# A change to a kernel

A Trainium2 kernel in raw Bass. Each change is traced through the code before it is run; then its result is given, and at the end why.

## The inputs

From the reference program:

~~~python
kernel_name = 'mk_cond_resid_d4_seqx_r4_9261a8'
~~~

The reference program's inputs, by name, type and shape:

~~~text
x: float32 [8, 256, 256]
cond_1024: float32 [8, 256]
L0_cond_W_z: float32 [256, 256]
L0_cond_U_z: float32 [256, 256]
L0_cond_C_z: float32 [256, 256]
L0_cond_b_z: float32 [256]
L0_cond_W_r: float32 [256, 256]
L0_cond_U_r: float32 [256, 256]
L0_cond_C_r: float32 [256, 256]
L0_cond_b_r: float32 [256]
L0_cond_W: float32 [256, 256]
L0_cond_U: float32 [256, 256]
L0_cond_C: float32 [256, 256]
L0_cond_b: float32 [256]
L1_cond_W_f: float32 [256, 256]
L1_cond_b_f: float32 [256]
L1_cond_W_i: float32 [256, 256]
L1_cond_b_i: float32 [256]
L1_cond_W_h: float32 [256, 256]
L1_cond_b_h: float32 [256]
L2_cond_Wk: float32 [256, 768]
L2_cond_Wr: float32 [256, 768]
L3_cond_gate_w: float32 [768, 4]
L3_cond_gate_b: float32 [4]
L3_cond_time_w: float32 [256, 8]
L3_cond_time_b: float32 [8]
L3_cond_ew1: float32 [4, 256, 1024]
L3_cond_eb1: float32 [4, 1024]
L3_cond_ew2: float32 [4, 1024, 256]
L3_cond_eb2: float32 [4, 256]
L3_cond_sw1: float32 [256, 1024]
L3_cond_sb1: float32 [1024]
L3_cond_sw2: float32 [1024, 256]
L3_cond_sb2: float32 [256]
~~~

## The kernel

This version passes the check below. Parts that the changes do not touch are left out, as marked.

~~~python
from contextlib import ExitStack
import concourse.bass as bass
from concourse import mybir
F32 = mybir.dt.float32
F16 = mybir.dt.float16
ACT = mybir.ActivationFunctionType
ALU = mybir.AluOpType
AX_X = mybir.AxisListType.X
P = 128
B, T, D = 8, 256, 256
K = D // P
TOK = B * T
SPLIT_SCALE = 64.0
UNSCALE = 1.0 / SPLIT_SCALE
EPS = 1e-8
E = 4
HID = 1024
FC = HID // P
TS = 16
TC = TS * B
N_TILES = T // TS
LAST_UP = TS - 2
MAX_BLOCKS = -(-(E + 1) * FC // (LAST_UP + 1))
CH = 8
CC = CH * B
PAIR = 2 * CH
LAST_UP = TS - 2
NT = 512
N_LOADS = TOK // NT
L_HEAD = T // 3
L_PROPRIO = T - 2 * L_HEAD
CUTS = [0, *sorted((L_HEAD % TS, 2 * L_HEAD % TS)), TS]
HEAD, WRIST = range(0, L_HEAD // TS), range(-(-L_HEAD // TS), 2 * L_HEAD // TS)
def networks(tile):
    masked = [1 + 2] if tile in HEAD else [1 + 1] if tile in WRIST else []
    return [m for m in range(E + 1) if m not in masked]
PIECE = 256
UNIT = 3 * PIECE
N_STAGE = 2
W1_PIECES = 3 * K * D // PIECE
BY_POOL = (1, 3, 6, 8, 11, 13)
ROUTED = 4
IN_LATE = 16 * 8
DOUBLED = K * D
SPLIT = 2 * 3 * K * D + 2 * (E + 1) * K * HID
N_PIECES = W1_PIECES + SPLIT // PIECE
N_UNITS = -(-N_PIECES // 3)
def build(nc, xT, condT, w0, u0, c0, b0, b1, split, gate_w, time_w, small_b, eb1, eb2,
          ident, bsel, lower, mask_tok, out):
    with ExitStack() as ctx:
        def sb(name, shape, dt=F32):
            return ctx.enter_context(nc.sbuf_tensor(name, shape, dt))
        def sem(name):
            return ctx.enter_context(nc.semaphore(name))
        X = sb("X", [P, K, TOK])
        pre = sb("pre", [P, 3 * K * TOK])
        bufG, bufI = (pre[:, i * K * TOK:(i + 1) * K * TOK].rearrange("p (j t) -> p j t", t=T) for i in range(2))
        temps = [2 * K * TOK]
        def temp(n):
            temps[0] += n
            return pre[:, temps[0] - n:temps[0]]
        f_c, i_c, c_c, sum_c, norm_f, norm_i = (temp(K * CC).rearrange("p (k n) -> p k n", k=K) for _ in range(6))
        decay_m, decay_a, decay = (temp(K * B * (CH + 1)).rearrange("p (j t) -> p j t", t=CH + 1) for _ in range(3))
        I = temp(P)
        x1_parts = temp(K * CC).bitcast(F16).rearrange("p (h k n) -> p h k n", h=2, k=K)
        rows_y = pre[:, :].rearrange("p (t c) -> p t c", c=3 * K * B)
        rows_last = sb("rows_last", [P, T, K * B])
        x_parts = sb("x_parts", [P, 2, 2, K, CC], F16)
# ... lines 69 to 71 left out
        U0h, U0l, W1h, W1l, W0h, W0l = (early[:, i, :].rearrange("p (g k n) -> p g k n", g=3, k=K) for i in range(6))
        late = early[:, :, :].rearrange("p i n -> p (i n)").bitcast(F32)
        G = late[:, 0:2 * MAX_BLOCKS * TC].rearrange("p (c j n) -> p c j n", c=2, n=TC)
# ... lines 75 to 80 left out
        WR, WK = (0, 1, 2), (5 + 2 * (E + 1) * K * HID // DOUBLED, 3, 4)
# ... lines 82 to 104 left out
        zeros, eps, mark = sb("zeros", [P, T]), sb("eps", [P, 1]), sb("mark", [P, 8])
# ... lines 106 to 121 left out
        bank = [ctx.enter_context(nc.psum_tensor(f"bank{i}", [P, 512], F32)) for i in range(8)]
        in_w0, in_u0, in_small, in_late = sem("in_w0"), sem("in_u0"), sem("in_small"), sem("in_late")
        in_eb2 = sem("in_eb2")
        in_x = [sem(f"in_x{i}") for i in range(N_LOADS)]
# ... lines 126 to 134 left out
        rh_hi_ready, rh_32_ready, rh_lo_ready = sem("rh_hi_ready"), sem("rh_32_ready"), sem("rh_lo_ready")
        h_hi_ready, h_32_ready, h_lo_ready = sem("h_hi_ready"), sem("h_32_ready"), sem("h_lo_ready")
        zh_ready, x1_added = sem("zh_ready"), sem("x1_added")
        last_info, suffix_ready, weighted_ready = sem("last_info"), sem("suffix_ready"), sem("weighted_ready")
        x1_ready, last_psum, last_gates, last_norm, last_decay, sgc_ready, hidden_ready = (sem(n) for n in (
            "x1_ready", "last_psum", "last_gates", "last_norm", "last_decay", "sgc_ready", "hidden_ready"))
        x2_double, x2_hi, x2_parts, x3_hi = sem("x2_double"), sem("x2_hi"), sem("x2_parts"), sem("x3_hi")
# ... lines 142 to 165 left out
        def piece_scale(n):
            doubled = isinstance(n, int) and (n in (W1_PIECES, W1_PIECES + 1) or n >= N_PIECES - 2)
            return SPLIT_SCALE * (2 if doubled else 1)
        def chunk_pieces(t0, c):
            if c == 0:
                return list(range(W1_PIECES))
            n = [t0 * 3 // CH + 3 + j if isinstance(t0, int) else t0 * 3 // CH + (3 + j) for j in range(3)]
            return [i for i in n if not isinstance(i, int) or i < N_PIECES]
        HI_STEPS = lambda c: (0, 1, 2, 3, 4, 5) if c == 0 else (0, 1, 5)
        LO_PLACES = lambda c: tuple((u, 0) for u in range(1, 7)) if c == 0 else ((0, 1), (5, 0), (7, 0))
        @block.sync
        def _(sp):
            sp.dma_start(stage_w0, w0).then_inc(in_w0, 16)
            for i in range(N_LOADS):
                cols = slice(i * NT, (i + 1) * NT)
                sp.dma_start(X[:, :, cols], xT[:, :, cols]).then_inc(in_x[i], 16)
                if i == 0:
                    sp.dma_start(stage_c0, c0).then_inc(in_small, 16)
                    for dst, src in ((cond[:, :, :], condT), (b0s[:, :], b0), (I[:, :], ident)):
                        sp.dma_start(dst, src).then_inc(in_small, 16)
                    sp.dma_start(stage_u0, u0).then_inc(in_u0, 16)
            for dst, src in ((b1s[:, :], b1), (eb1s[:, :], eb1), (gws[:, :, :], gate_w),
                             (tws[:, :, :], time_w), (sbb[:, :], small_b), (low[:, :], lower), (bs[:, :], bsel),
                             (mtok[:, :, :], mask_tok)):
                sp.dma_start(dst, src).then_inc(in_late, 16)
            for n in range(N_UNITS):
                if n >= N_STAGE:
                    sp.wait_ge(stage_free, 3 * (n - N_STAGE + 1))
                m = min(UNIT, W1_PIECES * PIECE + SPLIT - n * UNIT)
                sp.dma_start(stage[:, n % N_STAGE, 0:m], split[:, n * UNIT:n * UNIT + m]).then_inc(staged[n % N_STAGE], 16)
            sp.wait_ge(hh_psum, T)
            sp.dma_start(eb2b, eb2).then_inc(in_eb2, 16)
            for r in range(N_TILES):
                if r in BY_POOL:
                    sp.wait_ge(pool_out_ready, BY_POOL.index(r) + 1)
                else:
                    sp.wait_ge(out_ready, r + 1 - sum(i < r for i in BY_POOL))
                sp.dma_start(out[:, r * TS:(r + 1) * TS, :].rearrange("b t d -> t b d"),
                             rows_last[:, r * TS:(r + 1) * TS, :].rearrange("p t c -> p (t c)")).then_inc(out_done, 16)
            sp.wait_ge(out_done, 16 * N_TILES)
        flat3 = lambda t: t.rearrange("p a c -> p (a c)")
        def halves(t):
            return t.rearrange("p (k b) -> p k b", k=K)
        def routed_rows(t0, m):
            if m < E:
                return flat3(rows_y[:, bass.ds(t0, TS), :])[:, (m - 1) * D:m * D]
            return flat3(rows_last[:, bass.ds(t0, TS), :])
# ... lines 213 to 253 left out
        def project(out_, wh, wl, m, parts, start):
            cols = slice(m * P, (m + 1) * P)
            for k in range(K):
                for n, (w, h) in enumerate(((wh, 0), (wl, 0), (wh, 1))):
                    last = nc.tensor.matmul(out_, w[:, k, cols], parts[:, h, k, :].rearrange("p (t b) -> p t b", b=B),
                                            start=start and k == 0 and n == 0, stop=False, skip_group_check=True)
            return last
        chunk_bank = lambda n: bank[n][:, 0:CC * K].rearrange("p (t m b) -> p t m b", t=CH, m=K)
        RZH = [[chunk_bank(2 * g + c) for g in range(3)] for c in range(2)]
        GF, O = ([bank[n][:, 0:CH * gates * K * 2 * B].rearrange("p (t g h b) -> p t g h b", t=CH, h=2, b=B) for n in banks]
                 for gates, banks in ((2, (2, 3)), (1, (4, 7))))
        P1 = [bank[6 + n][:, 0:CC].rearrange("p (t b) -> p t b", b=B) for n in range(2)]
        L1_ORDER = ((0, 0), (1, 0), (0, 1), (1, 1), (2, 0), (2, 1))
        def gate_products(psum, wh, wl, a, gate, part, blocks=range(K)):
            for m in blocks:
                for k in range(K):
                    for w in ((wh, wl) if part == "hi" else (wh,)):
                        last = nc.tensor.matmul(psum[:, m, :], w[:, gate, k, m * P:(m + 1) * P], a[:, k * B:(k + 1) * B],
                                                start=False, stop=False, skip_group_check=True)
            return last
        def blocks_of(s, nets):
            blocks = [(p, m, f) for p, m in enumerate(nets) for f in range(FC)]
            n = LAST_UP + 1
            return blocks[s * len(blocks) // n:(s + 1) * len(blocks) // n] if 0 <= s < n else []
# ... lines 278 to 293 left out
        def _(pe):
# ... lines 295 to 301 left out
            def condition0(c, g):
                for h in range(2):
                    v = v0_parts[:, h:h + 1, g * K * B:(g + 1) * K * B]
                    nc.tensor.matmul(bank[2 * g + c % 2][:, 0:CC * K].rearrange("p (t n) -> p t n", t=CH), I64[:, :],
                                     v.broadcast_to([P, CH, K * B]), start=h == 0, stop=False, skip_group_check=True)
            def project0(c, g, m):
                project(RZH[c % 2][g][:, :, m, :], W0h[:, g], W0l[:, g], m, x_parts[:, c % 2], start=False)
            def project1(n):
                g, m = L1_ORDER[n]
                return project(P1[n % 2], W1h[:, g], W1l[:, g], m, x1_parts, start=True)
            def chunk0(t0, c):
                for u in range(CH):
                    t = t0 + u
                    R, Z, H = (RZH[c % 2][g][:, u] for g in range(3))
                    h16 = hs16[:, :, 1]
                    pe.wait_ge(h_hi_ready, t + 1)
                    gate_products(R, U0h, U0l, h16, 0, "hi")
                    pe.wait_ge(h_lo_ready, t + 1)
                    gate_products(R, U0h, U0l, hl_, 0, "lo").then_inc(r_psum, 1)
                    gate_products(Z, U0h, U0l, h16, 1, "hi")
                    gate_products(Z, U0h, U0l, hl_, 1, "lo").then_inc(z_psum, 1)
                    ahead = c < T // CH - 1
                    if ahead and 1 <= u <= 3 * K:
                        project0(c + 1, (u - 1) // K, (u - 1) % K)
                    pe.wait_ge(rh_hi_ready, t + 1)
                    gate_products(H, U0h, U0l, rhh, 2, "hi")
                    pe.wait_ge(rh_lo_ready, t + 1)
                    gate_products(H, U0h, U0l, rhl, 2, "lo").then_inc(hh_psum, 1)
                    if ahead and u < 2:
                        for g in ((0, 1), (2,))[u]:
                            condition0(c + 1, g)
                    if c >= 1 and 1 <= u <= 3 * K:
                        if c == 1 and u == 1:
                            pe.wait_ge(stage_free, W1_PIECES)
                        project1(u - 1)
# ... lines 337 to 349 left out
            for c in range(T // CH - 2, T // CH):
                chunk0(c * CH, c)
            pe.wait_ge(x1_ready, 1)
            for n in range(3 * K):
                if n >= 1:
                    pe.wait_ge(last_gates, n)
                project1(n).then_inc(last_psum, 1)
            def project2(c, n):
                g, m = divmod(n, K)
                banks, at = (GF, n) if g < 2 else (O, m)
                project(banks[c % 2][:, :, at, 0, :], gate_at(Sh, WK[g]), gate_at(Sl, WK[g]), m, x_parts[:, c % 2],
                        start=at == 0)
            def step2(t, s):
                c, u = divmod(s, CH)
                step_gf, step_o = GF[c % 2][:, u], O[c % 2][:, u]
                def low_weights(psum, gate, blocks):
                    for m in blocks:
                        for k in range(K):
                            nc.tensor.matmul(psum[:, (gate % 2) * K + m, 0, :], gate_at(Sl, WR[gate])[:, k, m * P:(m + 1) * P],
                                             hh_[:, k * B:(k + 1) * B], start=False, stop=False, skip_group_check=True)
                def high_weights(psum, gate):
                    for m in range(K):
                        for k in range(K):
                            last = nc.tensor.matmul(psum[:, (gate % 2) * K + m], gate_at(Sh, WR[gate])[:, k, m * P:(m + 1) * P],
                                                    h_parts[:, :, k * B:(k + 1) * B], start=False, stop=False,
                                                    skip_group_check=True)
                    return last
                pe.wait_ge(s_hi_ready, t + 1)
                low_weights(step_gf, 0, range(K))
                low_weights(step_gf, 1, range(K))
                low_weights(step_o, 2, range(1))
                pe.wait_ge(s_lo_ready, t + 1)
                high_weights(step_gf, 0)
                high_weights(step_gf, 1).then_inc(gf_psum, 1)
                low_weights(step_o, 2, range(1, K))
                high_weights(step_o, 2).then_inc(o_psum, 1)
                if 1 <= u <= 3 * K:
                    if u == 1:
                        pe.wait_ge(x2_parts, t + (2 * CH - u))
                    project2(c + 1, u - 1)
# ... lines 390 to 440 left out
            def tile(t0, nets, parity):
                for s in range(TS):
                    step2(t0 + s, s)
                    step3(t0 + s, s, nets, x3_parts[:, 1 - parity])
# ... lines 445 to 453 left out
        def _(act):
            nc.scalar.preload_act_table(ACT.Sigmoid)
            act.wait_ge(in_w0, 16)
            nc.scalar.activation(flat4(W0h), stage_w0, ACT.Identity, scale=SPLIT_SCALE).then_inc(w0_hi, 1)
            act.wait_ge(in_small, 64)
            nc.scalar.activation(sgc[:, :, :], cond[:, :, :], ACT.Sigmoid).then_inc(sgc_ready, 1)
            act.wait_ge(in_u0, 16)
            nc.scalar.activation(flat4(U0h), stage_u0, ACT.Identity, scale=SPLIT_SCALE).then_inc(u0_hi, 1)
            def gate1(n):
                g, m = L1_ORDER[n]
                dst = (f_c, i_c, c_c)[g][:, m, :].rearrange("p (t b) -> p t b", b=B)
                return nc.scalar.activation(dst, P1[n % 2], ACT.Sigmoid if g < 2 else ACT.Identity,
                                            bias=b1s[:, g * K + m:g * K + m + 1], scale=UNSCALE)
            def guarded(dst):
                src = norm_f[:, :, :].rearrange("p k (t b) -> p k b t", b=B)
                return nc.scalar.activation(dst.rearrange("p (k b) t -> p k b t", k=K), src, ACT.Identity, bias=eps[:, 0:1])
            def split_high(n, t0, c, j):
                unit = j // 3 if c == 0 else (c + 1) % N_STAGE
                if j % 3 == 0:
                    act.wait_ge(staged[unit], 16 if c == 0 else t0 + 16 + CH * (c % 2))
                nc.scalar.activation(piece(n)[0], stage[:, unit, j % 3 * PIECE:(j % 3 + 1) * PIECE], ACT.Identity,
                                     scale=piece_scale(n)).then_inc(split_hi, CH)
            def chunk0(t0, c):
                for u in range(CH):
                    t = t0 + u
                    R, Z, H = (RZH[c % 2][g][:, u].rearrange("p m b -> p (m b)") for g in range(3))
                    act.wait_ge(r_psum, t + 1)
                    nc.scalar.activation(gr[:, :], R, ACT.Sigmoid, scale=UNSCALE).then_inc(r_sig, 1)
                    act.wait_ge(z_psum, t + 1)
                    nc.scalar.activation(fma_m[:, :, 1], Z, ACT.Sigmoid, scale=UNSCALE).then_inc(z_sig, 1)
                    act.wait_ge(hh_psum, t + 1)
                    nc.scalar.activation(fma_ab[:, :, 0], H, ACT.Tanh, scale=UNSCALE).then_inc(hh_tanh, 1)
                    if c >= 1 and u >= 2:
                        if c == 1 and u == 2:
                            act.wait_ge(in_late, IN_LATE)
                        ins = gate1(u - 2)
                        if c == T // CH - 1 and u == CH - 1:
                            ins.then_inc(last_gates, 1)
                    if c >= 2 and u == 2:
                        guarded(decay_m[:, :, 1:])
                    if c >= 2 and u == 3:
                        guarded(bufG[:, :, bass.ds(t0 - 2 * CH, CH)])
                    for j, n in enumerate(chunk_pieces(t0, c)):
                        if HI_STEPS(c)[j] == u:
                            split_high(n, t0, c, j)
            for c in range(2):
                chunk0(c * CH, c)
            with act.Fori(PAIR, T - 2 * PAIR + 1, PAIR) as t0:
                for c in range(2):
                    chunk0(t0 + c * CH, 2 + c)
            for c in range(T // CH - 2, T // CH):
                chunk0(c * CH, c)
            act.wait_ge(last_norm, 1)
            guarded(decay_m[:, :, 1:])
            guarded(bufG[:, :, T - 2 * CH:T - CH]).then_inc(last_decay, 1)
            act.wait_ge(last_info, 1)
            for n in range(3 * K):
                act.wait_ge(last_psum, n + 1)
                gate1(n).then_inc(last_gates, 1)
            nc.scalar.preload_act_table(ACT.Gelu_apprx_tanh)
            act.wait_ge(last_norm, 2)
            guarded(decay_m[:, :, 1:])
            guarded(bufG[:, :, T - CH:T]).then_inc(last_decay, 1)
            def step2(t):
                act.wait_ge(gf_ready, t + 1)
                gates = gf_sum[:, :, :].rearrange("p (g m) b -> p g (m b)", g=2)
                nc.scalar.activation(cell_gates, gates, ACT.Tanh, scale=UNSCALE / 4)
                nc.scalar.activation(cell_add[:, :, 3], gates[:, 0], ACT.Tanh, scale=UNSCALE / 4).then_inc(gf_tanh, 1)
                act.wait_ge(o_ready, t + 1)
                nc.scalar.activation(gz[:, :], flat(o_sum[:, :, :]), ACT.Tanh, scale=UNSCALE / 4).then_inc(o_tanh, 1)
                act.wait_ge(c_ready, t + 1)
                nc.scalar.activation(tcell[:, :], cells[:, :, 4], ACT.Tanh).then_inc(c_tanh, 1)
# ... lines 526 to 537 left out
            def tile(t0, nets, _):
                for s in range(TS):
                    step2(t0 + s)
                    step3(t0 + s, s, nets)
# ... lines 542 to 549 left out
        def _(dve):
            steps = [0]
            def then_wait(ins):
                steps[0] += 1
                ins.then_inc(dve_step, 1)
                dve.wait_ge(dve_step, steps[0])
# ... lines 556 to 560 left out
            then_wait(nc.vector.memset(cell_buf[:, :], 0.0))
            for slot, factor in ((1, -1.0), (3, 1.0), (4, 0.5)):
                nc.vector.memset(cell_mul[:, :, slot], factor)
            nc.vector.memset(decay_m[:, :, :], 0.0)
            then_wait(nc.vector.memset(decay_a[:, :, :], 0.0))
            nc.vector.memset(hs32, 0.0).then_inc(h_32_ready, 1)
            nc.vector.memset(hs16[:, :, :], 0.0).then_inc(h_hi_ready, 1)
            nc.vector.memset(hl_, 0.0).then_inc(h_lo_ready, 1)
# ... lines 569 to 572 left out
            def x0_hi(t, c):
                return nc.vector.tensor_copy(x_parts[:, c % 2, 0], X[:, :, bass.ds(t * B, CC)])
            def x0_lo(t, c):
                return nc.vector.tensor_tensor(x_parts[:, c % 2, 1], X[:, :, bass.ds(t * B, CC)], x_parts[:, c % 2, 0],
                                               ALU.subtract)
# ... lines 578 to 595 left out
            def fma(out_):
                return nc.vector.tensor_tensor_scan(out_, flat3(fma_m), flat3(fma_ab), 0.0,
                                                    ALU.mult, ALU.add)
            def x1_hi(t):
                return nc.vector.tensor_tensor(x1_parts[:, 0], X[:, :, bass.ds(t * B, CC)], halves(zeros[:, 0:K * CC]), ALU.add)
            def x1_lo(t):
                return nc.vector.tensor_tensor(x1_parts[:, 1], X[:, :, bass.ds(t * B, CC)], x1_parts[:, 0], ALU.subtract)
            def gate_sum(k):
                return nc.vector.scalar_tensor_tensor(sum_c[:, k, :], f_c[:, k, :], EPS, i_c[:, k, :], ALU.add, ALU.add)
            def gate_inverse(k):
                return nc.vector.reciprocal(sum_c[:, k, :], sum_c[:, k, :])
            def normal_f():
                return nc.vector.tensor_tensor(norm_f, f_c, sum_c, ALU.mult)
            def normal_i():
                return nc.vector.tensor_tensor(norm_i, i_c, sum_c, ALU.mult)
            by_b = lambda ap: ap.rearrange("p k (t b) -> p k b t", b=B)
            def new_info(t):
                return nc.vector.tensor_tensor(bufI[:, :, bass.ds(t, CH)].rearrange("p (k b) t -> p k b t", k=K),
                                               by_b(norm_i), by_b(c_c), ALU.mult)
            def decay_scan():
                return nc.vector.tensor_tensor_scan(flat3(decay), flat3(decay_m), flat3(decay_a), 0.0, ALU.mult, ALU.add)
            def decay_carry():
                return nc.vector.tensor_copy(decay_a[:, :, 0], decay[:, :, CH])
            def add_decay(t):
                x = by_b(X[:, :, bass.ds(t * B, CC)])
                return nc.vector.tensor_tensor(x, x, decay[:, :, 1:].rearrange("p (k b) t -> p k b t", k=K), ALU.add)
            def split_low(n, t0, c, j):
                unit = j // 3 if c == 0 else (c + 1) % N_STAGE
                hi, lo = piece(n)
                dve.wait_ge(split_hi, (n + 1) * CH if isinstance(n, int) else t0 * 3 + CH * (4 + j))
                nc.vector.scalar_tensor_tensor(lo, stage[:, unit, j % 3 * PIECE:(j % 3 + 1) * PIECE], piece_scale(n), hi,
                                               ALU.mult, ALU.subtract).then_inc(stage_free, 1)
            def between(u, place, t0, c):
                x1, gates, tail, ahead = c >= 1, c >= 1, c >= 2, c < T // CH - 2
                if place == 0:
                    if u == 0 and x1:
                        x1_lo(t0 - CH)
                    if u == 1 and tail:
                        normal_f()
                    if u == 2 and tail:
                        new_info(t0 - 2 * CH)
                    if u == 3 and tail:
                        decay_scan()
                    if u == 4 and gates:
                        gate_sum(0)
                    if u == 5 and tail:
                        decay_carry()
                    if u == 6 and gates:
                        gate_sum(1)
                else:
                    if u == 1 and tail:
                        normal_i()
                    if u == 2 and ahead:
                        x0_hi(t0 + 2 * CH, c)
                    if u == 3 and tail:
                        add_decay(t0 - 2 * CH)
                    if u == 5 and ahead:
                        x0_lo(t0 + 2 * CH, c)
                    if u == 4 and gates:
                        gate_inverse(0)
                    if u == 6 and gates:
                        gate_inverse(1)
                    if u == 7:
                        x1_hi(t0)
                for j, n in enumerate(chunk_pieces(t0, c)):
                    if LO_PLACES(c)[j] == (u, place):
                        split_low(n, t0, c, j)
            def chunk0(t0, c):
                for u in range(CH):
                    t = t0 + u
                    h, new = hs32[:, u % 2, :, 1], hs32[:, (u + 1) % 2]
                    dve.wait_ge(r_sig, t + 1)
                    nc.vector.tensor_tensor(rhh[:, :], gr[:, :], h, ALU.mult).then_inc(rh_hi_ready, 1)
                    nc.vector.tensor_tensor(rh32, gr[:, :], h, ALU.mult).then_inc(rh_32_ready, 1)
                    dve.wait_ge(rh_32_ready, t + 1)
                    nc.vector.tensor_tensor(rhl[:, :], rh32, rhh[:, :], ALU.subtract).then_inc(rh_lo_ready, 1)
                    dve.wait_ge(z_sig, t + 1)
                    nc.vector.scalar_tensor_tensor(fma_ab[:, :, 1], fma_m[:, :, 1], 1.0, h, ALU.subtract, ALU.mult,
                                                   reverse0=True).then_inc(zh_ready, 1)
                    between(u, 0, t0, c)
                    dve.wait_ge(hh_tanh, t + 1)
                    dve.wait_ge(zh_ready, t + 1)
                    fma(flat3(hs16[:, :, :])).then_inc(h_hi_ready, 1)
                    fma(flat3(new)).then_inc(h_32_ready, 1)
                    dve.wait_ge(h_32_ready, t + 2)
                    nc.vector.tensor_tensor(hl_, new[:, :, 1], hs16[:, :, 1], ALU.subtract).then_inc(h_lo_ready, 1)
                    xs = X[:, :, bass.ds(t * B, B)]
                    nc.vector.tensor_tensor(xs, xs, halves(new[:, :, 1]), ALU.add).then_inc(x1_added, 1)
                    if u == CH - 1:
                        dve.wait_ge(x1_added, t + 1)
                    between(u, 1, t0, c)
# ... lines 687 to 693 left out
            for c in range(T // CH - 2, T // CH):
                chunk0(c * CH, c)
            def last_tail(n, t):
                then_wait(normal_i())
                if n == 1:
                    dve.wait_ge(last_gates, 1)
                new_info(t).then_inc(last_info, 1)
                dve.wait_ge(last_decay, n)
                then_wait(decay_scan())
                add_decay(t)
                then_wait(decay_carry())
            normal_f().then_inc(last_norm, 1)
            dve.wait_ge(last_norm, 1)
            x1_lo(T - CH).then_inc(x1_ready, 1)
            last_tail(1, T - 2 * CH)
            dve.wait_ge(last_gates, 1 + 4)
            for k in range(K):
                then_wait(gate_sum(k))
            for k in range(K):
                then_wait(gate_inverse(k))
            normal_f().then_inc(last_norm, 1)
            dve.wait_ge(last_gates, 1 + 3 * K)
            last_tail(2, T - CH)
            rows = lambda k: range(k * B, (k + 1) * B)
            for k in range(K):
                for j in rows(k):
                    ins = nc.vector.tensor_tensor_scan(bufG[:, j, ::-1], bufG[:, j, ::-1], zeros[:, :], 1.0,
                                                       ALU.mult, ALU.add)
                if k == 0:
                    ins.then_inc(suffix_ready, 1)
            ins.then_inc(suffix_ready, 1)
            for k in range(K):
                dve.wait_ge(suffix_ready, k + 1)
                half = slice(k * B, (k + 1) * B)
                nc.vector.tensor_tensor(bufI[:, half, :], bufI[:, half, :], bufG[:, half, :], ALU.mult)\
                    .then_inc(weighted_ready, 1)
            for k in range(K):
                dve.wait_ge(weighted_ready, k + 1)
                for j in rows(k):
                    ins = nc.vector.tensor_tensor_scan(bufI[:, j, :], bufI[:, j, :], zeros[:, :], 0.0, ALU.add, ALU.add)
            then_wait(ins)
            def add_hidden(a, z):
                x = by_b(X[:, :, a * B:z * B])
                ins = nc.vector.tensor_tensor(x, x, bufI[:, :, a:z].rearrange("p (k b) t -> p k b t", k=K), ALU.add)
                ins.then_inc(hidden_ready, z - a)
            for a, z in ((0, CH), (CH, TS)):
                add_hidden(a, z)
                if a == 0:
                    x, (hi, lo) = X[:, :, 0:CC], (x_parts[:, 0, h] for h in range(2))
                    dve.wait_ge(hidden_ready, CH)
                    nc.vector.tensor_scalar(hi, x, 2.0, None, ALU.mult).then_inc(x2_hi, CH)
                    dve.wait_ge(x2_hi, CH)
                    nc.vector.scalar_tensor_tensor(lo, x, 2.0, hi, ALU.mult, ALU.subtract).then_inc(x2_parts, CH)
# ... lines 747 to 759 left out
            def x3_low(t0, a, z, parity):
                hi, lo = (x3_parts[:, parity, h, :, a * B:z * B] for h in range(2))
                nc.vector.tensor_tensor(lo, X[:, :, bass.ds((t0 + a) * B, (z - a) * B)], hi, ALU.subtract)\
                    .then_inc(x3_split, z - a)
            nothing = lambda: None
            def step2(t, s, between, t0, parity):
                c, u = divmod(s, CH)
                def shares(gates, psum):
                    return nc.vector.tensor_reduce(gates[:, :, :], psum[c % 2][:, u].rearrange("p g h b -> p g b h"),
                                                   AX_X, ALU.add)
                dve.wait_ge(gf_psum, t + 1)
                shares(gf_sum, GF).then_inc(gf_ready, 1)
                between()
                dve.wait_ge(o_psum, t + 1)
                shares(o_sum, O).then_inc(o_ready, 1)
                dve.wait_ge(gf_tanh, t + 1)
                nc.vector.tensor_tensor_scan(flat3(cells[:, :, :]), flat3(cell_mul), flat3(cell_add), 0.0,
                                             ALU.mult, ALU.add).then_inc(c_ready, 1)
                dve.wait_ge(c_ready, t + 1)
                nc.vector.tensor_copy(cell_add[:, :, 1:3], cells[:, :, 4:5].broadcast_to([P, K * B, 2]))
                if s == CH + 1:
                    x3_high(t0, 0, CH, parity)
                if s == CH + 2:
                    x3_low(t0, 0, CH, parity)
                if s == TS - 1:
                    x3_high(t0, CH, TS - 1, parity)
                dve.wait_ge(c_tanh, t + 1)
                nc.vector.scalar_tensor_tensor(hh_, gz[:, :], 1.0, tcell[:, :], ALU.add, ALU.mult)\
                    .then_inc(s_hi_ready, 1)
                h = h32[:, s % 2, :]
                nc.vector.scalar_tensor_tensor(h, gz[:, :], 1.0, tcell[:, :], ALU.add, ALU.mult)\
                    .then_inc(s_32_ready, 1)
                dve.wait_ge(s_32_ready, t + 1)
                nc.vector.tensor_tensor(hl_, h, hh_, ALU.subtract).then_inc(s_lo_ready, 1)
                xs = X[:, :, bass.ds(t * B, B)]
                nc.vector.scalar_tensor_tensor(xs, halves(h), 0.5, xs, ALU.mult, ALU.add).then_inc(x3_added, 1)
                if s == TS - 1:
                    dve.wait_ge(x3_added, t + 1)
                    x3_high(t0, TS - 1, TS, parity)
                    dve.wait_ge(x3_hi, t + 1)
                    x3_low(t0, CH, TS, parity)
# ... lines 801 to 830 left out
                    nc.vector.tensor_reduce(halves(sums[:, i * K * B:(i + 1) * K * B]), x[:, :, :, a:z], AX_X, ALU.add)\
                        .then_inc(part_ready, 1)
            for s in range(TS):
                step2(s, s, nothing, 0, 0)
                if s < N_TILES - 1:
                    add_hidden((s + 1) * TS, (s + 2) * TS)
            dve.wait_ge(in_late, IN_LATE)
            dve.wait_ge(in_eb2, 16)
            def tile(t0, nets, parity):
                for s in range(TS):
                    t = t0 + s
                    step2(t, s, lambda: hidden_low(t, s, nets), t0, parity)
                    hidden_high(t, s, nets)
                    if s < len(stretches):
                        stretch_sums(t0 - TS, (s,))
                    finished_rows(t, s, nets, t0 - TS)
            over_tiles(dve, tile)
            nets = networks(N_TILES - 1)
            def tail_blocks(s):
                hidden_high(T + s, s, nets)
                hidden_low(T + s + 1, s + 1, nets)
                finished_rows(T + s, s, nets, T - TS)
# ... lines 853 to 936 left out
def kernel(**inputs):
# ... lines 938 to 941 left out
    def halves_first(w):
        return w.reshape(K, P, -1).transpose(1, 0, 2)
    def columns(*bs):
        return np.concatenate(bs).reshape(-1, P).T
    def gates(*ws):
        return np.stack([halves_first(w) for w in ws], axis=1).reshape(P, -1)
# ... lines 948 to 982 left out
    aps = {n: nc.dram_tensor("in_" + n, a.shape, mybir.dt.from_np(a.dtype), kind="ExternalInput").ap()
           for n, a in arrays.items()}
    out = nc.dram_tensor("out_0", (B, T, D), F32, kind="ExternalOutput").ap()
# ... lines 986 to 989 left out
~~~

## The check

Each version is built for the chip and then run in the instruction-level simulator with its race detector on. The run must end, and the outputs must be finite and agree with the reference within bounds. A version can fail by a data race, a semaphore race, a deadlock, NaN or inf, wrong values, a read of memory that it has not written, or a refusal by the build. The simulator fills memory that was never written with NaN and refuses most reads of bytes that still belong to an earlier tile.

## Change 1, to the kernel above

~~~diff
--- before.py
+++ after.py
@@ -54,13 +54,22 @@
             return ctx.enter_context(nc.semaphore(name))
         X = sb("X", [P, K, TOK])
         pre = sb("pre", [P, 3 * K * TOK])
-        bufG, bufI = (pre[:, i * K * TOK:(i + 1) * K * TOK].rearrange("p (j t) -> p j t", t=T) for i in range(2))
+        bufU = pre[:, K * TOK:2 * K * TOK].rearrange("p (j t) -> p j t", t=T)
         temps = [2 * K * TOK]
         def temp(n):
             temps[0] += n
             return pre[:, temps[0] - n:temps[0]]
-        f_c, i_c, c_c, sum_c, norm_f, norm_i = (temp(K * CC).rearrange("p (k n) -> p k n", k=K) for _ in range(6))
-        decay_m, decay_a, decay = (temp(K * B * (CH + 1)).rearrange("p (j t) -> p j t", t=CH + 1) for _ in range(3))
+        fi_c = temp(2 * K * CC).rearrange("p (g k n) -> p g k n", g=2, k=K)
+        f_c, i_c = fi_c[:, 0], fi_c[:, 1]
+        norm_fi = temp(2 * K * CC).rearrange("p (g k n) -> p g k n", g=2, k=K)
+        norm_f, norm_i = norm_fi[:, 0], norm_fi[:, 1]
+        c_c, sum_c = (temp(K * CC).rearrange("p (k n) -> p k n", k=K) for _ in range(2))
+        decay_m, decay_a, decay, info, kept, one_first = (
+            temp(K * B * (CH + 1)).rearrange("p (j t) -> p j t", t=CH + 1) for _ in range(6))
+        suffix = temp(K * B * (CH + 1) + 1)
+        chunk_f, chunk_one = (temp(K * B * (T // CH)).rearrange("p (j c) -> p j c", c=T // CH) for _ in range(2))
+        later = pre[:, 0:K * B * (T // CH) + 1]
+        later_f = pre[:, 1024:1024 + K * B * (T // CH)].rearrange("p (j c) -> p j c", c=T // CH)
         I = temp(P)
         x1_parts = temp(K * CC).bitcast(F16).rearrange("p (h k n) -> p h k n", h=2, k=K)
         rows_y = pre[:, :].rearrange("p (t c) -> p t c", c=3 * K * B)
@@ -135,7 +144,7 @@
         rh_hi_ready, rh_32_ready, rh_lo_ready = sem("rh_hi_ready"), sem("rh_32_ready"), sem("rh_lo_ready")
         h_hi_ready, h_32_ready, h_lo_ready = sem("h_hi_ready"), sem("h_32_ready"), sem("h_lo_ready")
         zh_ready, x1_added = sem("zh_ready"), sem("x1_added")
-        last_info, suffix_ready, weighted_ready = sem("last_info"), sem("suffix_ready"), sem("weighted_ready")
+        last_info, x0_hi_ready, x1_hi_ready = sem("last_info"), sem("x0_hi_ready"), sem("x1_hi_ready")
         x1_ready, last_psum, last_gates, last_norm, last_decay, sgc_ready, hidden_ready = (sem(n) for n in (
             "x1_ready", "last_psum", "last_gates", "last_norm", "last_decay", "sgc_ready", "hidden_ready"))
         x2_double, x2_hi, x2_parts, x3_hi = sem("x2_double"), sem("x2_hi"), sem("x2_parts"), sem("x3_hi")
@@ -172,7 +181,7 @@
             n = [t0 * 3 // CH + 3 + j if isinstance(t0, int) else t0 * 3 // CH + (3 + j) for j in range(3)]
             return [i for i in n if not isinstance(i, int) or i < N_PIECES]
         HI_STEPS = lambda c: (0, 1, 2, 3, 4, 5) if c == 0 else (0, 1, 5)
-        LO_PLACES = lambda c: tuple((u, 0) for u in range(1, 7)) if c == 0 else ((0, 1), (5, 0), (7, 0))
+        LO_PLACES = lambda c: tuple((u, 0) for u in range(1, 7)) if c == 0 else ((1, 1), (7, 0), (7, 1))
         @block.sync
         def _(sp):
             sp.dma_start(stage_w0, w0).then_inc(in_w0, 16)
@@ -263,6 +272,7 @@
         GF, O = ([bank[n][:, 0:CH * gates * K * 2 * B].rearrange("p (t g h b) -> p t g h b", t=CH, h=2, b=B) for n in banks]
                  for gates, banks in ((2, (2, 3)), (1, (4, 7))))
         P1 = [bank[6 + n][:, 0:CC].rearrange("p (t b) -> p t b", b=B) for n in range(2)]
+        P1_LAST = [bank[6 + n % 2][:, n // 2 * CC:(n // 2 + 1) * CC].rearrange("p (t b) -> p t b", b=B) for n in range(3 * K)]
         L1_ORDER = ((0, 0), (1, 0), (0, 1), (1, 1), (2, 0), (2, 1))
         def gate_products(psum, wh, wl, a, gate, part, blocks=range(K)):
             for m in blocks:
@@ -306,9 +316,9 @@
                                      v.broadcast_to([P, CH, K * B]), start=h == 0, stop=False, skip_group_check=True)
             def project0(c, g, m):
                 project(RZH[c % 2][g][:, :, m, :], W0h[:, g], W0l[:, g], m, x_parts[:, c % 2], start=False)
-            def project1(n):
+            def project1(n, psum=P1 * K * 2):
                 g, m = L1_ORDER[n]
-                return project(P1[n % 2], W1h[:, g], W1l[:, g], m, x1_parts, start=True)
+                return project(psum[n], W1h[:, g], W1l[:, g], m, x1_parts, start=True)
             def chunk0(t0, c):
                 for u in range(CH):
                     t = t0 + u
@@ -351,9 +361,9 @@
                 chunk0(c * CH, c)
             pe.wait_ge(x1_ready, 1)
             for n in range(3 * K):
-                if n >= 1:
-                    pe.wait_ge(last_gates, n)
-                project1(n).then_inc(last_psum, 1)
+                if n == 1:
+                    pe.wait_ge(last_gates, 1)
+                project1(n, P1_LAST).then_inc(last_psum, 1)
             def project2(c, n):
                 g, m = divmod(n, K)
                 banks, at = (GF, n) if g < 2 else (O, m)
@@ -459,14 +469,20 @@
             nc.scalar.activation(sgc[:, :, :], cond[:, :, :], ACT.Sigmoid).then_inc(sgc_ready, 1)
             act.wait_ge(in_u0, 16)
             nc.scalar.activation(flat4(U0h), stage_u0, ACT.Identity, scale=SPLIT_SCALE).then_inc(u0_hi, 1)
-            def gate1(n):
+            def gate1(n, psum=P1 * K * 2):
                 g, m = L1_ORDER[n]
                 dst = (f_c, i_c, c_c)[g][:, m, :].rearrange("p (t b) -> p t b", b=B)
-                return nc.scalar.activation(dst, P1[n % 2], ACT.Sigmoid if g < 2 else ACT.Identity,
+                return nc.scalar.activation(dst, psum[n], ACT.Sigmoid if g < 2 else ACT.Identity,
                                             bias=b1s[:, g * K + m:g * K + m + 1], scale=UNSCALE)
             def guarded(dst):
-                src = norm_f[:, :, :].rearrange("p k (t b) -> p k b t", b=B)
+                src = norm_f.rearrange("p k (t b) -> p k b t", b=B)
                 return nc.scalar.activation(dst.rearrange("p (k b) t -> p k b t", k=K), src, ACT.Identity, bias=eps[:, 0:1])
+            def x0_high(t, c):
+                return nc.scalar.activation(x_parts[:, c % 2, 0], X[:, :, bass.ds(t * B, CC)], ACT.Identity)\
+                    .then_inc(x0_hi_ready, CH)
+            def x1_high(t):
+                return nc.scalar.activation(x1_parts[:, 0], X[:, :, bass.ds(t * B, CC)], ACT.Identity)\
+                    .then_inc(x1_hi_ready, CH)
             def split_high(n, t0, c, j):
                 unit = j // 3 if c == 0 else (c + 1) % N_STAGE
                 if j % 3 == 0:
@@ -481,6 +497,13 @@
                     nc.scalar.activation(gr[:, :], R, ACT.Sigmoid, scale=UNSCALE).then_inc(r_sig, 1)
                     act.wait_ge(z_psum, t + 1)
                     nc.scalar.activation(fma_m[:, :, 1], Z, ACT.Sigmoid, scale=UNSCALE).then_inc(z_sig, 1)
+                    if u == 0 and c >= 1:
+                        act.wait_ge(x1_added, t0)
+                        x1_high(t0 - CH)
+                    if u == 1 and c < T // CH - 2:
+                        if c == 0:
+                            act.wait_ge(in_x[0], 16)
+                        x0_high(t0 + 2 * CH, c)
                     act.wait_ge(hh_psum, t + 1)
                     nc.scalar.activation(fma_ab[:, :, 0], H, ACT.Tanh, scale=UNSCALE).then_inc(hh_tanh, 1)
                     if c >= 1 and u >= 2:
@@ -491,29 +514,29 @@
                             ins.then_inc(last_gates, 1)
                     if c >= 2 and u == 2:
                         guarded(decay_m[:, :, 1:])
-                    if c >= 2 and u == 3:
-                        guarded(bufG[:, :, bass.ds(t0 - 2 * CH, CH)])
                     for j, n in enumerate(chunk_pieces(t0, c)):
                         if HI_STEPS(c)[j] == u:
                             split_high(n, t0, c, j)
             for c in range(2):
                 chunk0(c * CH, c)
+            for i in range(1, N_LOADS):
+                act.wait_ge(in_x[i], 16)
             with act.Fori(PAIR, T - 2 * PAIR + 1, PAIR) as t0:
                 for c in range(2):
                     chunk0(t0 + c * CH, 2 + c)
             for c in range(T // CH - 2, T // CH):
                 chunk0(c * CH, c)
+            act.wait_ge(x1_added, T)
+            x1_high(T - CH)
             act.wait_ge(last_norm, 1)
-            guarded(decay_m[:, :, 1:])
-            guarded(bufG[:, :, T - 2 * CH:T - CH]).then_inc(last_decay, 1)
+            guarded(decay_m[:, :, 1:]).then_inc(last_decay, 1)
             act.wait_ge(last_info, 1)
             for n in range(3 * K):
                 act.wait_ge(last_psum, n + 1)
-                gate1(n).then_inc(last_gates, 1)
+                gate1(n, P1_LAST).then_inc(last_gates, 1)
             nc.scalar.preload_act_table(ACT.Gelu_apprx_tanh)
             act.wait_ge(last_norm, 2)
-            guarded(decay_m[:, :, 1:])
-            guarded(bufG[:, :, T - CH:T]).then_inc(last_decay, 1)
+            guarded(decay_m[:, :, 1:]).then_inc(last_decay, 1)
             def step2(t):
                 act.wait_ge(gf_ready, t + 1)
                 gates = gf_sum[:, :, :].rearrange("p (g m) b -> p g (m b)", g=2)
@@ -561,8 +584,12 @@
             then_wait(nc.vector.memset(cell_buf[:, :], 0.0))
             for slot, factor in ((1, -1.0), (3, 1.0), (4, 0.5)):
                 nc.vector.memset(cell_mul[:, :, slot], factor)
-            nc.vector.memset(decay_m[:, :, :], 0.0)
-            then_wait(nc.vector.memset(decay_a[:, :, :], 0.0))
+            for t in (decay_m, decay_a, info, kept, one_first, chunk_f, chunk_one):
+                ins = nc.vector.memset(t[:, :, :], 0.0)
+            then_wait(ins)
+            nc.vector.memset(one_first[:, :, 0], 1.0)
+            nc.vector.memset(chunk_one[:, :, 0], 1.0)
+            nc.vector.memset(suffix[:, K * B * (CH + 1):], 1.0)
             nc.vector.memset(hs32, 0.0).then_inc(h_32_ready, 1)
             nc.vector.memset(hs16[:, :, :], 0.0).then_inc(h_hi_ready, 1)
             nc.vector.memset(hl_, 0.0).then_inc(h_lo_ready, 1)
@@ -596,22 +623,30 @@
             def fma(out_):
                 return nc.vector.tensor_tensor_scan(out_, flat3(fma_m), flat3(fma_ab), 0.0,
                                                     ALU.mult, ALU.add)
-            def x1_hi(t):
-                return nc.vector.tensor_tensor(x1_parts[:, 0], X[:, :, bass.ds(t * B, CC)], halves(zeros[:, 0:K * CC]), ALU.add)
             def x1_lo(t):
                 return nc.vector.tensor_tensor(x1_parts[:, 1], X[:, :, bass.ds(t * B, CC)], x1_parts[:, 0], ALU.subtract)
             def gate_sum(k):
                 return nc.vector.scalar_tensor_tensor(sum_c[:, k, :], f_c[:, k, :], EPS, i_c[:, k, :], ALU.add, ALU.add)
             def gate_inverse(k):
                 return nc.vector.reciprocal(sum_c[:, k, :], sum_c[:, k, :])
-            def normal_f():
-                return nc.vector.tensor_tensor(norm_f, f_c, sum_c, ALU.mult)
-            def normal_i():
-                return nc.vector.tensor_tensor(norm_i, i_c, sum_c, ALU.mult)
+            def normal():
+                return nc.vector.tensor_tensor(norm_fi, fi_c, sum_c[:, None, :, :].broadcast_to([P, 2, K, CC]), ALU.mult)
             by_b = lambda ap: ap.rearrange("p k (t b) -> p k b t", b=B)
-            def new_info(t):
-                return nc.vector.tensor_tensor(bufI[:, :, bass.ds(t, CH)].rearrange("p (k b) t -> p k b t", k=K),
+            def new_info():
+                return nc.vector.tensor_tensor(info[:, :, 1:].rearrange("p (k b) t -> p k b t", k=K),
                                                by_b(norm_i), by_b(c_c), ALU.mult)
+            def kept_carry():
+                return nc.vector.tensor_tensor(info[:, :, 1], info[:, :, 1], kept[:, :, CH], ALU.add)
+            def kept_scan():
+                return nc.vector.tensor_tensor_scan(flat3(kept), flat3(info), flat3(decay_m), 0.0, ALU.add, ALU.mult)
+            def suffix_scan():
+                return nc.vector.tensor_tensor_scan(suffix[:, K * B * (CH + 1) - 1::-1], flat3(decay_m)[:, ::-1],
+                                                    flat3(one_first)[:, ::-1], 1.0, ALU.mult, ALU.add)
+            suffix_at = lambda n: suffix[:, n:n + K * B * (CH + 1)].rearrange("p (j t) -> p j t", t=CH + 1)
+            def chunk_product(c):
+                return nc.vector.tensor_copy(chunk_f[:, :, bass.ds(c, 1)], suffix_at(0)[:, :, 1:2])
+            def kept_to_end(t):
+                return nc.vector.tensor_tensor(bufU[:, :, bass.ds(t, CH)], kept[:, :, 1:], suffix_at(1)[:, :, 1:], ALU.mult)
             def decay_scan():
                 return nc.vector.tensor_tensor_scan(flat3(decay), flat3(decay_m), flat3(decay_a), 0.0, ALU.mult, ALU.add)
             def decay_carry():
@@ -628,35 +663,41 @@
             def between(u, place, t0, c):
                 x1, gates, tail, ahead = c >= 1, c >= 1, c >= 2, c < T // CH - 2
                 if place == 0:
-                    if u == 0 and x1:
-                        x1_lo(t0 - CH)
+                    if u == 0 and c >= 3:
+                        kept_to_end(t0 - 3 * CH)
                     if u == 1 and tail:
-                        normal_f()
+                        normal()
                     if u == 2 and tail:
-                        new_info(t0 - 2 * CH)
+                        new_info()
                     if u == 3 and tail:
                         decay_scan()
+                    if u == 4 and tail:
+                        suffix_scan()
+                    if u == 5 and tail:
+                        kept_scan()
+                    if u == 6 and gates:
+                        gate_sum(1)
+                    if u == 6 and tail:
+                        decay_carry()
+                else:
+                    if u == 0 and x1:
+                        dve.wait_ge(x1_hi_ready, t0)
+                        x1_lo(t0 - CH)
+                    if u == 2 and ahead:
+                        dve.wait_ge(x0_hi_ready, t0 + CH)
+                        x0_lo(t0 + 2 * CH, c)
+                    if u == 2 and tail:
+                        kept_carry()
+                    if u == 3 and tail:
+                        add_decay(t0 - 2 * CH)
                     if u == 4 and gates:
                         gate_sum(0)
-                    if u == 5 and tail:
-                        decay_carry()
-                    if u == 6 and gates:
-                        gate_sum(1)
-                else:
-                    if u == 1 and tail:
-                        normal_i()
-                    if u == 2 and ahead:
-                        x0_hi(t0 + 2 * CH, c)
-                    if u == 3 and tail:
-                        add_decay(t0 - 2 * CH)
-                    if u == 5 and ahead:
-                        x0_lo(t0 + 2 * CH, c)
-                    if u == 4 and gates:
+                    if u == 4 and tail:
+                        chunk_product((t0 - CH) // CH)
+                    if u == 5 and gates:
                         gate_inverse(0)
                     if u == 6 and gates:
                         gate_inverse(1)
-                    if u == 7:
-                        x1_hi(t0)
                 for j, n in enumerate(chunk_pieces(t0, c)):
                     if LO_PLACES(c)[j] == (u, place):
                         split_low(n, t0, c, j)
@@ -694,49 +735,53 @@
             for c in range(T // CH - 2, T // CH):
                 chunk0(c * CH, c)
             def last_tail(n, t):
-                then_wait(normal_i())
-                if n == 1:
-                    dve.wait_ge(last_gates, 1)
-                new_info(t).then_inc(last_info, 1)
+                then_wait(kept_carry())
                 dve.wait_ge(last_decay, n)
-                then_wait(decay_scan())
-                add_decay(t)
-                then_wait(decay_carry())
-            normal_f().then_inc(last_norm, 1)
+                suffix_scan()
+                decay_scan()
+                then_wait(kept_scan())
+            kept_to_end(T - 3 * CH)
+            normal().then_inc(last_norm, 1)
             dve.wait_ge(last_norm, 1)
+            dve.wait_ge(last_gates, 1)
+            new_info().then_inc(last_info, 1)
+            dve.wait_ge(last_info, 1)
+            dve.wait_ge(x1_hi_ready, T)
             x1_lo(T - CH).then_inc(x1_ready, 1)
             last_tail(1, T - 2 * CH)
-            dve.wait_ge(last_gates, 1 + 4)
+            then_wait(chunk_product(T // CH - 1))
+            kept_to_end(T - 2 * CH)
+            add_decay(T - 2 * CH)
+            decay_carry()
+            n = K * B * (T // CH)
+            nc.vector.memset(later_f[:, :, T // CH - 1], 1.0)
+            nc.vector.memset(later[:, n:], 1.0)
+            then_wait(nc.vector.tensor_tensor_scan(later[:, n - 1::-1], flat3(chunk_f)[:, ::-1], flat3(chunk_one)[:, ::-1],
+                                                   1.0, ALU.mult, ALU.add))
             for k in range(K):
+                dve.wait_ge(last_gates, 1 + 2 * (k + 1))
                 then_wait(gate_sum(k))
-            for k in range(K):
                 then_wait(gate_inverse(k))
-            normal_f().then_inc(last_norm, 1)
+            normal().then_inc(last_norm, 1)
+            dve.wait_ge(last_norm, 2)
             dve.wait_ge(last_gates, 1 + 3 * K)
+            then_wait(new_info())
             last_tail(2, T - CH)
-            rows = lambda k: range(k * B, (k + 1) * B)
-            for k in range(K):
-                for j in rows(k):
-                    ins = nc.vector.tensor_tensor_scan(bufG[:, j, ::-1], bufG[:, j, ::-1], zeros[:, :], 1.0,
-                                                       ALU.mult, ALU.add)
-                if k == 0:
-                    ins.then_inc(suffix_ready, 1)
-            ins.then_inc(suffix_ready, 1)
-            for k in range(K):
-                dve.wait_ge(suffix_ready, k + 1)
-                half = slice(k * B, (k + 1) * B)
-                nc.vector.tensor_tensor(bufI[:, half, :], bufI[:, half, :], bufG[:, half, :], ALU.mult)\
-                    .then_inc(weighted_ready, 1)
-            for k in range(K):
-                dve.wait_ge(weighted_ready, k + 1)
-                for j in rows(k):
-                    ins = nc.vector.tensor_tensor_scan(bufI[:, j, :], bufI[:, j, :], zeros[:, :], 0.0, ALU.add, ALU.add)
-            then_wait(ins)
+            nc.vector.tensor_tensor(later_f[:, :, 0:T // CH - 1],
+                                    later[:, 1:n + 1].rearrange("p (j c) -> p j c", c=T // CH)[:, :, 1:],
+                                    suffix_at(0)[:, :, 1:2].broadcast_to([P, K * B, T // CH - 1]), ALU.mult)
+            then_wait(kept_to_end(T - CH))
+            def weigh_hidden(a, z):
+                chunks = slice(a // CH, z // CH)
+                u = bufU[:, :, a:z].rearrange("p j (c t) -> p j c t", t=CH)
+                return nc.vector.tensor_tensor(u, u, later_f[:, :, chunks, None].broadcast_to([P, K * B, (z - a) // CH, CH]),
+                                               ALU.mult)
             def add_hidden(a, z):
                 x = by_b(X[:, :, a * B:z * B])
-                ins = nc.vector.tensor_tensor(x, x, bufI[:, :, a:z].rearrange("p (k b) t -> p k b t", k=K), ALU.add)
+                ins = nc.vector.tensor_tensor(x, x, bufU[:, :, a:z].rearrange("p (k b) t -> p k b t", k=K), ALU.add)
                 ins.then_inc(hidden_ready, z - a)
             for a, z in ((0, CH), (CH, TS)):
+                then_wait(weigh_hidden(a, z))
                 add_hidden(a, z)
                 if a == 0:
                     x, (hi, lo) = X[:, :, 0:CC], (x_parts[:, 0, h] for h in range(2))
@@ -831,9 +876,12 @@
                     nc.vector.tensor_reduce(halves(sums[:, i * K * B:(i + 1) * K * B]), x[:, :, :, a:z], AX_X, ALU.add)\
                         .then_inc(part_ready, 1)
             for s in range(TS):
-                step2(s, s, nothing, 0, 0)
+                more = (s + 1) * TS, (s + 2) * TS
+                step2(s, s, (lambda: weigh_hidden(*more)) if s < N_TILES - 1 else nothing, 0, 0)
+                if s == N_TILES - 3:
+                    add_decay(T - CH)
                 if s < N_TILES - 1:
-                    add_hidden((s + 1) * TS, (s + 2) * TS)
+                    add_hidden(*more)
             dve.wait_ge(in_late, IN_LATE)
             dve.wait_ge(in_eb2, 16)
             def tile(t0, nets, parity):
~~~

### Trace

1. The hunks, in order.
- Buffers: `bufG, bufI` become `bufU` = `pre[4096:8192]`. The temps are regrouped (`fi_c`, `norm_fi`, `info`, `kept`, `one_first`, `suffix`, `chunk_f`, `chunk_one`), and `later` and `later_f` sit in `pre[0:4096]`.
- Semaphores: `suffix_ready` and `weighted_ready` go; `x0_hi_ready` and `x1_hi_ready` come.
- `LO_PLACES` becomes (1,1), (7,0), (7,1).
- `P1_LAST`: six 64-column areas in banks 6 and 7.
- PE: `project1` takes `psum`; the last loop waits on `last_gates` only at n == 1.
- ACT: `gate1(psum)`, `x0_high`, `x1_high`, load waits, no guarded copy into `bufG`.
- DVE setup: new memsets.
- DVE functions: `normal`, `new_info`, `kept_*`, `suffix_scan`, `chunk_product`.
- `between` is reordered, with `kept_to_end` under `c >= 3`.
- The tail is rewritten; `weigh_hidden` is added there and in the first 15 `step2` calls, and `add_decay(T - CH)` moves to s = 13.

2. Space inside `pre` (12288 fp32). The temps start at 8192: 256 + 256 + 256 for the gates, 6·144 = 864, 145, 2·512 = 1024, then 128 + 128. The sum of the printed ones is 3057, below 4096. `x1_parts` is 128 fp32 seen as 256 fp16 = 2·2·64. `later` covers 0:513 and `later_f` 1024:1536. There is no overlap with `bufU`.

3. Does the reversed scan give suffix products? `decay_m[:, :, 0]` is 0 and `one_first[:, :, 0]` is 1. Backwards from t = 8 the state is m8, m7·m8, ..., m1···m8, then 0·state + 1 = 1 for the next row. `suffix_at(1)[j, t]` is the product of m after t; for t = 8 it is the next row's 1, and for j = 15 it is index 144, set by `memset(suffix[:, K * B * (CH + 1):], 1.0)`. The form is right.

4. Is the kept recurrence right? `kept_scan` computes (info + state)·m, and column 0 gives 0. `kept_carry` adds the previous `kept[:, :, CH]` to info column 1 at (2,1), after `new_info` at (2,0) and before `kept_scan` at (5,0). Multiplying by the later decays gives the old weighted cumulative sum.

5. Chunk products. `chunk_product((t0 - CH) // CH)` in body n stores F of chunk n−2 at index n−1; the tail stores F30 at 31. The reversed scan then gives `later[j, i]` = F(i−1)···F30, with 1 at i = 0. `later_f[c]` reads `later[j, c+2]` times F31, that is F(c+1)···F31. For c = 30 it reads the next row's 1, or `later[:, n:]` = 1 for the last row. The indexing closes.

6. `x1_high` waits `x1_added >= t0`, and DVE waits `x1_hi_ready >= t0` at (0,1). Body n = 1 gives 8 against 8; n = 31 gives 248; the tail gives 256 = T. PE reads `x1_parts` from u = 1, behind `rh_lo_ready` of u = 1, which follows `x1_lo`. At the next u = 0 ACT overwrites only after `z_psum`, behind the project1 of u = 6 on the in-order PE. `x0_high` yields 8(n+1), matching `t0 + CH`. Its X input is covered by `in_x[0]` for chunks 2 and 3 and by the other loads' waits after that. No cycle: ACT issues both before it waits for `hh_psum`.

7. The gates on DVE. `gate_sum(0)` at (4,1) follows gates 0 and 1 of u = 2 and 3. `gate_sum(1)` at (6,0) follows gates 2 and 3, through `r_sig` of u = 6. `normal` at (1,0) precedes ACT's `guarded` at u = 2, and decay_m's readers at u = 3, 4, 5 precede its next write. `split_low` still follows ACT's `split_high` through `split_hi`.

8. Which chunks does `kept_to_end` write? The new line is `if u == 0 and c >= 3: kept_to_end(t0 - 3 * CH)`. ACT's loop is `with act.Fori(PAIR, T - 2 * PAIR + 1, PAIR) as t0` with `chunk0(t0 + c * CH, 2 + c)`, so c is not the true chunk number: it is 2 for every even chunk and 3 for every odd one. DVE's own loop (lines 687 to 693) is left out. Its `chunk0` has the same arguments and the printed tail is the same `range(T // CH - 2, T // CH)`, and the seven unseen lines are not touched by the diff. If it has the same form:
- t0 = 16, c = 2 (chunk 2): nothing is due, and it is skipped.
- c = 3 (chunk 3): writes chunk 0.
- t0 = 32, c = 2 (chunk 4): chunk 1 is due, but 2 >= 3 is false, so it is skipped. c = 3 (chunk 5) writes chunk 2.
- Middle trip t0 = 128: chunk 16 skips chunk 13; chunk 17 writes 14.
- Last trip t0 = 224: chunk 28 skips 25; chunk 29 writes 26.
- Tail: chunks 30 and 31 carry the real c and write 27 and 28; the code after writes 29, 30 and 31.

Chunks 1, 3, ..., 25 of `bufU` are never written. By chunk 5, `suffix` and `kept` have moved on, so nothing catches up.

9. Is the missing data used? `for a, z in ((0, CH), (CH, TS))` runs `weigh_hidden(8, 16)`: it reads `bufU[:, :, 8:16]`, chunk 1, multiplies it by `later_f` and feeds `add_hidden` into X. The old code wrote every chunk, since `new_info` ran under `c >= 2`. With no printed writer of that region the bytes are the NaN fill. Whether staging views in the omitted lines also lie there is not shown; then the values would be stale instead. X reaches `x2` parts, the second layer and the output.

10. `P1_LAST` against the banks. PE writes n = 2 into bank 6, columns 64:128, with only the wait at n = 1. That `last_gates >= 1` comes from chunk 31's final gate, not from `gate1(0, P1_LAST)`, which reads bank 6 columns 0:64. Bytes are disjoint, and `start=True` clears only bits of finished groups. The Trainium skill's PSUM page says a TensorE write and a ScalarE read of one bank and quadrant at the same time are a collision even at disjoint columns. Nothing orders the two, so a bank conflict is possible. It depends on timing or on whether the detector goes by bank; ACT's read starts after `last_psum` 1 while PE still has the six products of n = 1 in bank 7.

11. The tail. `last_norm`, `last_info` and `last_decay` count to 2, 1 and 2. ACT passes `last_norm >= 1`, increments `last_decay`, then waits for `last_info`. DVE's `last_gates` waits are 1, 3, 5 and 7, all reachable. `norm_f` is rewritten only after ACT's `guarded`, behind `last_decay >= 1`. No hang is seen. `add_decay(T - CH)` at s = 13 precedes `add_hidden` for the last tile at s = 14, and `decay` still holds the last chunk.

12. Weighing. The skipped `kept_to_end` on even chunks in the register loop holds on every schedule, given a DVE loop like ACT's. The bank overlap comes earlier in time but is only possible. The forecast is NaN from the unwritten chunks of `bufU`, with a bank conflict or a reported unwritten read as the alternatives.

Verdict before the run: it produces NaN or inf (chance of passing: 8 in 100).

### Result

The version failed with a data race.

~~~text
PsumBankConflict: PSUM bank conflict (core 0): Activation READ(bank6) and the earlier PE WRITE(bank6) both use PSUM bank 6, partitions 0-31, and nothing orders them: the earlier instruction is PE instruction #11716 and engine Activation is only synchronized with PE instructions through #11694.
Prior Instruction I-2737 :  PE Matmult out=[dt.float32@bank6_set+128:[[512, 128], [1, 64]]] in=[dt.float16@pre_set+22306:[[24576, 128], [1, 64]], dt.float16@early_set+4352:[[9216, 128], [1, 128]]] start_tensor_calc=False stop_tensor_calc=False tile_size=(128, 128) tile_position=(0, 0) 
Current Instruction I-12020 : ACT Activation wait:S[last_psum]>=1 out=[dt.float32@pre_set+8192:[[12288, 128], [1, 64]]] in=[dt.float32@bank6_set:[[512, 128], [1, 64]], dt.float32@b1s_set:[[6, 128], [1, 1]], 0.015625, 0] func=ActivationFunctionType.Sigmoid  update:S[last_gates]++1
~~~

## Trying a fix

Step 10 found it: PE's n = 2 matmul at `bank6_set+128` meets ACT's `last_psum>=1` read of bank 6. PE needs `last_gates >= n`, which counts `gate1(n - 2)`. Step 8's skipped even chunks (DVE loop likely like ACT's) need `kept_to_end` under `tail`.

~~~diff
--- before.py
+++ after.py
@@ -362,6 +362,6 @@
             pe.wait_ge(x1_ready, 1)
             for n in range(3 * K):
-                if n == 1:
-                    pe.wait_ge(last_gates, 1)
+                if n >= 1:
+                    pe.wait_ge(last_gates, n)
                 project1(n, P1_LAST).then_inc(last_psum, 1)
             def project2(c, n):
@@ -664,6 +664,4 @@
                 x1, gates, tail, ahead = c >= 1, c >= 1, c >= 2, c < T // CH - 2
                 if place == 0:
-                    if u == 0 and c >= 3:
-                        kept_to_end(t0 - 3 * CH)
                     if u == 1 and tail:
                         normal()
@@ -697,4 +695,6 @@
                     if u == 5 and gates:
                         gate_inverse(0)
+                    if u == 5 and tail:
+                        kept_to_end(t0 - 2 * CH)
                     if u == 6 and gates:
                         gate_inverse(1)
@@ -741,5 +741,4 @@
                 decay_scan()
                 then_wait(kept_scan())
-            kept_to_end(T - 3 * CH)
             normal().then_inc(last_norm, 1)
             dve.wait_ge(last_norm, 1)
~~~

Each PE write waits for the previous ACT read of its bank, and the counts 1 to 5 are all reachable. `kept_to_end` now follows both scans in the same body, with the `h_32_ready` wait between, so bodies 2 to 31 write chunks 0 to 29 and the tail writes 30 and 31. No offset goes negative. The remaining risk is a hidden hazard in the later `weigh_hidden` steps or in omitted lines; a pass is more likely than not. Chance of passing: 80 in 100.

The patched version passed the check.

The run confirms that the two patches together pass; neither was tested alone, and no chip ran them. The returned waits cure the bank fault but give up PE's run-ahead, so `P1_LAST` lets PE run no further ahead than in the first kernel. "PE's n = 2 matmul at `bank6_set+128`" is false: element 128 is 4 // 2 · 64, so n = 4. "Step 8's skipped even chunks" is loose: in step 8's reading the bodies of even chunks skip the call, and the chunks of `bufU` left unwritten are the odd ones, 1 to 25. "bodies 2 to 31 write chunks 0 to 29" rests on a guess at DVE's left-out loop.

## Why change 1 failed

The Trainium skill's PSUM page decides it: two engines on one bank and quadrant must be ordered, even at disjoint columns. The first kernel had that order in `if n >= 1: pe.wait_ge(last_gates, n)`, where n = 2 waited for `gate1(0)`. On a chip an overlap raises `PSUM_COLLISION` and can return wrong reads; whether these two overlap in time was not run.

The trace in hindsight. Step 12 went wrong: "The bank overlap comes earlier in time but is only possible." Step 10 had the mechanism and the rule, then softened it to "It depends on timing or on whether the detector goes by bank". The check counts PSUM bank conflicts as races, and the missing order is certain. It also precedes `weigh_hidden(8, 16)`, where unwritten `bufU` bytes would first be read. Step 10 also named n = 2 only and thought of PE as still busy with n = 1; nothing holds n = 4 either, and that is the pair reported.

The `bufU` fault of steps 8 and 9 was never run by itself. It is likely, since ACT's loop passes 2 and 3 as c. The patched version moves `kept_to_end` to (5,1) under `tail`, and its pass fits that reading but does not prove it.

To carry over. When a change gives matmul outputs new column areas and drops the per-product wait, list the banks: any two accesses by different engines to one bank and quadrant, reads or writes, need an order even at disjoint columns. Rank such an unordered pair above a later value fault.
